# A change to a kernel

A Trainium2 kernel in Tile. Each change is traced through the code before it is run; then its result is given, and at the end why.

## The inputs

The reference program's inputs, by name, type and shape:

~~~text
x: float32 [8, 128, 64, 64]
L0_conv_off_w: float32 [27, 128, 3, 3]
L0_conv_off_b: float32 [27]
L0_conv_w: float32 [128, 128, 3, 3]
L0_conv_b: float32 [128]
L0_conv_gamma: float32 [128]
L0_conv_beta: float32 [128]
L1_conv_gate_w: float32 [4, 128]
L1_conv_gate_b: float32 [4]
L1_conv_gate_bias: float32 [4]
L1_conv_expert_w: float32 [4, 128, 128, 3, 3]
L1_conv_expert_b: float32 [4, 128]
L1_conv_shared_w: float32 [128, 128, 3, 3]
L1_conv_shared_b: float32 [128]
~~~

## The kernel

This version passes the check below. Parts that the changes do not touch are left out, as marked.

~~~python
from contextlib import ExitStack
import concourse.bass as bass
import concourse.tile as tile
from concourse import mybir
from concourse._compat import with_exitstack
from concourse.masks import make_identity
F32 = mybir.dt.float32
I32 = mybir.dt.int32
AF = mybir.ActivationFunctionType
ALU = mybir.AluOpType
AX = mybir.AxisListType
PSUM = bass.MemoryType.PSUM
DRAM = bass.MemoryType.DRAM
P = 128
H = W = 64
HW = H * W
HP = WP = H + 2
TAPS = 9
NT = HW // P
CH = 512
NCH = HW // CH
TPC = CH // P
TH = NT // 2
NQ = HP * WP // P
TQ = 4
MARGIN = WP + 1
NE = 4
TOPK = 2
GN_EPS = 1e-5
BN_EPS = 1e-5
REACH = 2
NR = 2 * REACH + 1
T = 6
Q = T + 2 * REACH
QQ = Q * Q
NT1 = (H + 2) // T
WB = W + 2
ROWPAD = REACH + 1
NQI = H + 2 * ROWPAD
YSTEP = TAPS * WB
XSTEP = TAPS * T
GROW = NR * YSTEP
HROW = NT1 * NR * XSTEP
LATER = 4
WP6 = W + 2 * ROWPAD
# ... lines 46 to 64 left out
):
    nc = tc.nc
    B = x.shape[0]
    const = ctx.enter_context(tc.tile_pool(name="const", bufs=1))
    small = ctx.enter_context(tc.tile_pool(name="small", bufs=2))
    dram = ctx.enter_context(tc.tile_pool(name="dram", bufs=1, space=DRAM))
    ps_s = ctx.enter_context(tc.tile_pool(name="ps_s", bufs=1, space=PSUM))
    gsel = const.tile([P, 32, 4], F32, name="gsel")
# ... lines 73 to 82 left out
    nhalf = const.tile([P, 1], F32, name="nhalf")
    nc.gpsimd.memset(nhalf, -0.5)
    db_sb = const.tile([P, 1], F32, name="db_sb")
    gamma_sb = const.tile([P, 1], F32, name="gamma_sb")
    beta_sb = const.tile([P, 1], F32, name="beta_sb")
    ydram = [dram.tile([P, HW], F32, name=f"yd{b}") for b in range(B)]
    ymv = const.tile([P, 2], F32, name="ymv")
    def rsqrt(dst, var, eps):
        ve = small.tile([P, 1], F32, name="ve")
        nc.vector.tensor_scalar(ve, var, eps, None, ALU.add)
        nc.gpsimd.tensor_tensor(dst, ve, nhalf, ALU.pow)
    def group_affine(stats, scale=None, shift=None):
        mv = small.tile([P, 2], F32, name="mv")
        nc.vector.bn_aggr(mv, stats)
        pm = ps_s.tile([P, 4], F32, name="pm", tag="pss")
        nc.tensor.matmul(pm[:, 0:1], lhsT=gsel, rhs=mv[:, 0:1], start=True, stop=True)
        d = small.tile([P, 1], F32, name="d")
        nc.vector.tensor_tensor(d, mv[:, 0:1], pm[:, 0:1], ALU.subtract)
        e = small.tile([P, 1], F32, name="e")
        nc.vector.scalar_tensor_tensor(e, d, d, mv[:, 1:2], ALU.mult, ALU.add)
        pv = ps_s.tile([P, 4], F32, name="pv", tag="pss")
        nc.tensor.matmul(pv[:, 0:1], lhsT=gsel, rhs=e, start=True, stop=True)
        gm = small.tile([P, 1], F32, name="gm")
        nc.vector.tensor_tensor(gm, mv[:, 0:1], d, ALU.subtract)
        if scale is None:
            scale = small.tile([P, 1], F32, name="scale")
            shift = small.tile([P, 1], F32, name="shift")
        rsqrt(scale, pv[:, 0:1], GN_EPS)
        nc.vector.scalar_tensor_tensor(shift, gm, -1.0, scale, ALU.mult, ALU.mult)
        pooled = small.tile([P, 1], F32, name="pooled")
        nc.vector.tensor_tensor(pooled, d, scale, ALU.mult)
        return scale, shift, pooled
    def clear_border(t):
        nc.gpsimd.memset(t[:, 0, :], 0.0)
        nc.gpsimd.memset(t[:, HP - 1, :], 0.0)
        nc.gpsimd.memset(t[:, 1 : HP - 1, 0:1], 0.0)
        nc.gpsimd.memset(t[:, 1 : HP - 1, WP - 1 : WP], 0.0)
    def padded(pool, name):
        t = pool.tile([P, HP, WP], F32, name=name)
        clear_border(t)
        return t
    rowwise = [dram.tile([27, HW], F32, name=f"rowwise{b}") for b in range(B)]
    colwise = [dram.tile([TAPS, W, H], F32, name=f"colwise{b}") for b in range(B)]
    tables_of = [[dram.tile([NQI * max(GROW, HROW)], F32, name=f"tab{a}{i}") for i in range(2)] for a in "yx"]
    y_table, x_table = ([t[b % 2] for b in range(B)] for t in tables_of)
    steps = const.tile([P, NR], F32, name="steps")
    for r in range(NR):
        nc.gpsimd.memset(steps[:, r : r + 1], float(REACH - r))
    ones_r = const.tile([P, 1], F32, name="ones_r")
    nc.gpsimd.memset(ones_r, 0.0)
    for j in range(4):
        nc.gpsimd.memset(ones_r[32 * j : 32 * j + 18], 1.0)
    most = const.tile([P, B], F32, name="most")
    pads = [const.tile([P, NQI, W], F32, name=f"pad{i}") for i in range(2)]
    count_i = const.tile([1, 1], I32, name="count_i")
    def dense():
        with ExitStack() as st:
            st.enter_context(tc.manual_schedule())
            a1 = st.enter_context(tc.tile_pool(name="d1", bufs=1))
            a2 = st.enter_context(tc.tile_pool(name="d2", bufs=2))
            a3 = st.enter_context(tc.tile_pool(name="d3", bufs=2))
            a6 = st.enter_context(tc.tile_pool(name="d6", bufs=5))
            ps_c = st.enter_context(tc.tile_pool(name="ps_c", bufs=2, space=PSUM))
            ps_q = st.enter_context(tc.tile_pool(name="ps_q", bufs=3, space=PSUM))
            ps_y = st.enter_context(tc.tile_pool(name="ps_y", bufs=1, space=PSUM))
            ps_t = st.enter_context(tc.tile_pool(name="ps_t", bufs=1, space=PSUM))
            picked = [a1.tile([P, NT1, Q, Q], F32, name=f"picked{i}") for i in range(2)]
            for t in pads:
                nc.gpsimd.memset(t[:, 0:ROWPAD], 0.0)
                nc.gpsimd.memset(t[:, ROWPAD + H :], 0.0)
            for t in picked:
                nc.gpsimd.memset(t[:, 0, :, 0:ROWPAD], 0.0)
                nc.gpsimd.memset(t[:, NT1 - 1, :, Q - ROWPAD :], 0.0)
            offw_sb = a1.tile([P, TAPS, 32], F32, name="offw_sb")
            nc.gpsimd.memset(offw_sb[:, :, 27:32], 0.0)
            offu_sb = [a1.tile([P, 3, 32], F32, name=f"offu_sb{i}") for i in range(2)]
            offb_sb = a1.tile([P, 1], F32, name="offb_sb")
            nc.gpsimd.memset(offb_sb, 0.0)
            ident = a1.tile([P, P], F32, name="ident")
            nc.gpsimd.memset(ident, 1.0)
# ... lines 163 to 166 left out
            combos = [a1.tile([P, H // 2, W], F32, name=f"combo{i}") for i in range(2)]
            flat = combos[1].rearrange("p h w -> p (h w)")
            off_y, mask = (
                flat[0:WB, i * YSTEP : (i + 1) * YSTEP].rearrange(
                    "p (u v j) -> p u v j", u=3, v=3
                )
                for i in range(2)
            )
            off_x = flat[0:WB, 2 * YSTEP : 2 * YSTEP + TAPS * (WP6 - 1) + ROWPAD]
            x_wts = [a1.tile([P, NT1, T, TAPS, T], F32, name=f"xwts{i}") for i in range(3)]
            y_wts = [a1.tile([P, T, TAPS, WB], F32, name=f"ywts{i}") for i in range(2)]
            for t in (y_wts[0], x_wts[0]):
                nc.gpsimd.memset(t, 0.0)
            samples = [a1.tile([P, TAPS, T + 2, WB], F32, name=f"samples{i}") for i in range(2)]
            dw_sb = a1.tile([P, TAPS, P], F32, name="dw_sb")
            ystats = a1.tile([P, B, NT1, 6], F32, name="ystats")
            ymvs = a1.tile([P, B, 2], F32, name="ymvs")
            xts, ss = {}, {}
            bands = [(b, j) for b in range(B) for j in range(NT1)]
            def tables(b):
                def pause(n):
                    for _ in range(n):
                        yield
                if b == B:
                    return
                pad = pads[b % 2]
                others = (nc.sync, nc.sync) if b else (nc.scalar, nc.gpsimd)
                for q in range(4):
                    rows = slice(16 * q, 16 * q + 16)
                    nc.sync.dma_start(
                        out=pad[:, ROWPAD + 16 * q : ROWPAD + 16 * q + 16],
                        in_=x[b].rearrange("c (h w) -> c h w", w=W)[:, rows],
                    )
                    yield from pause(5)
                yield from pause(3)
                stats = small.tile([P, NCH, 6], F32, name="stats")
                part = [
                    pad[:, ROWPAD + 8 * c : ROWPAD + 8 * c + 8].rearrange("p h w -> p (h w)")
                    for c in range(NCH)
                ]
# ... lines 207 to 209 left out
                mv = small.tile([P, 2], F32, name="mv")
                nc.vector.bn_aggr(mv, stats)
                yield from pause(3)
                pm = ps_s.tile([P, 4], F32, name="pm", tag="pss")
                nc.tensor.matmul(pm[:, 0:1], lhsT=gsel, rhs=mv[:, 0:1], start=True, stop=True)
                yield from pause(3)
                d = small.tile([P, 1], F32, name="d")
                nc.vector.tensor_tensor(d, mv[:, 0:1], pm[:, 0:1], ALU.subtract)
                ev = small.tile([P, 1], F32, name="e")
                nc.vector.scalar_tensor_tensor(ev, d, d, mv[:, 1:2], ALU.mult, ALU.add)
                gm = small.tile([P, 1], F32, name="gm")
                nc.vector.tensor_tensor(gm, mv[:, 0:1], d, ALU.subtract)
                yield from pause(2)
                pv = ps_s.tile([P, 4], F32, name="pv", tag="pss")
                nc.tensor.matmul(pv[:, 0:1], lhsT=gsel, rhs=ev, start=True, stop=True)
                yield from pause(3)
                ve = small.tile([P, 1], F32, name="ve")
                nc.vector.tensor_scalar(ve, pv[:, 0:1], GN_EPS, None, ALU.add)
                yield from pause(2)
                scale = small.tile([P, 1], F32, name="scale")
                nc.gpsimd.tensor_tensor(scale, ve, nhalf, ALU.pow)
                yield from pause(3)
                shift = small.tile([P, 1], F32, name="shift")
                nc.vector.scalar_tensor_tensor(shift, gm, -1.0, scale, ALU.mult, ALU.mult)
                yield
                for c in range(0, NCH, 2):
                    nc.scalar.activation(part[c], part[c], AF.Identity, bias=shift, scale=scale)
                    nc.vector.tensor_scalar(
                        part[c + 1], part[c + 1], scale, shift, ALU.mult, ALU.add
                    )
                    yield
                yield from pause(2)
                om = a1.tile([P, 2, HW // 4], F32, name="om", tag="om")
# ... lines 243 to 246 left out
                def combine(j):
# ... lines 248 to 251 left out
                    for half in range(2):
                        rows = [
                            pad[:, ROWPAD - 1 + H // 2 * half + i :][:, 0 : H // 2 : 2]
                            for i in (lo, hi)
# ... lines 256 to 262 left out
                weight_of = {
                    0: offw_sb[:, 0:3], 1: offu_sb[0], 2: offu_sb[1], 3: offw_sb[:, 6:9]
                }
                pcs = {}
                def tap(j, kx):
                    if kx == 1:
                        pcs[j] = ps_c.tile([P, CH], F32, name="pc")
                    lo, hi = max(0, 1 - kx), min(W, W + 1 - kx)
                    for q in range(4):
                        nc.tensor.matmul(
                            pcs[j][32 * q : 32 * q + 32].rearrange("p (h w) -> p h w", w=W)[
                                :, :, lo:hi
                            ],
                            lhsT=weight_of[j][:, kx],
                            rhs=combo_of[j][:, 8 * q : 8 * q + 8, lo + kx - 1 : hi + kx - 1],
                            start=(kx == 1), stop=(kx == 2),
                            skip_group_check=True,
                        )
                def taken(j):
                    return pcs.pop(j).rearrange("p (t w) -> p t w", w=W)
                for j in (1, 2):
                    yield from combine(j)
# ... lines 285 to 290 left out
                yield from pause(3)
                nc.scalar.activation(even, taken(1), AF.Identity, bias=offb_sb)
                yield from combine(0)
                yield
# ... lines 295 to 314 left out
                yield
                nc.scalar.copy(omc, omr.rearrange("p (h w) -> p w h", w=W))
                yield from pause(4)
                for j in range(4):
                    nc.sync.dma_start(
                        out=rowwise[b][:, j * HW // 4 : (j + 1) * HW // 4],
                        in_=omr[32 * j : 32 * j + 27],
# ... lines 322 to 326 left out
                nc.vector.tensor_reduce(
                    most[:, b : b + 1], omr, AX.X, ALU.max, apply_absolute_value=True
                )
                if b == 0:
                    for t in (y_wts[1], x_wts[1], x_wts[2]):
                        nc.vector.memset(t, 0.0)
                yield from pause(9)
                for k in range(3):
                    rows = slice(k, k + H)
                    for t, c in ((off_y, 3 * k), (mask, 2 * TAPS + 3 * k)):
                        one = t[rows, 0, k, 0:1]
                        nc.sync.dma_start(
                            out=bass.AP(
                                tensor=one.tensor, offset=one.offset,
                                ap=[list(one.ap[0]), [3 * WB + 1, 3], [1, W]],
                            ),
                            in_=rowwise[b][c : c + 3].rearrange("s (h w) -> h s w", w=W),
                        )
                    one = off_x[rows, k * 3 * (WP6 - 1) + ROWPAD :]
                    others[k % 2].dma_start(
                        out=bass.AP(
                            tensor=one.tensor, offset=one.offset,
                            ap=[list(one.ap[0]), [WP6, 3], [1, H]],
                        ),
                        in_=colwise[b][k::3].rearrange("s w h -> w s h"),
                    )
                yield from pause(14)
                nc.scalar.activation(mask, mask, AF.Sigmoid)
                if b:
                    work = a1.tile([WB, 2, 2, YSTEP], F32, name="work", tag="om")
                    tents = [[work[:, a, i % 2] for i in range(NR)] for a in range(2)]
                else:
                    tents = []
                    for t in samples:
                        flat = t.rearrange("p k r w -> p (k r w)")
                        tents.append(
                            [flat[0:WB, i * YSTEP : (i + 1) * YSTEP] for i in range(NR)]
                        )
                one = off_x[:, ROWPAD:]
                by_bands = bass.AP(
                    tensor=one.tensor, offset=one.offset,
                    ap=[list(one.ap[0]), [T, NT1], [WP6 - 1, TAPS], [1, T]],
                )
                def store(i):
                    r = NR - 1 - i
                    nc.sync.dma_start(
                        out=bass.AP(
                            tensor=y_table[b].tensor,
                            offset=y_table[b].offset + i * GROW + r * YSTEP,
                            ap=[[GROW, WB], [1, YSTEP]],
                        ),
                        in_=tents[0][i],
                    )
                    nc.sync.dma_start(
                        out=bass.AP(
                            tensor=x_table[b].tensor,
                            offset=x_table[b].offset + i * HROW + r * XSTEP,
                            ap=[[HROW, WB], [NR * XSTEP, NT1], [1, XSTEP]],
                        ),
                        in_=tents[1][i].rearrange("p (n k) -> p n k", n=NT1),
                    )
                for i in range(NR):
                    ty, tx = tents[0][i], tents[1][i]
                    step = steps[0:WB, i : i + 1]
                    nc.scalar.activation(
                        tx.rearrange("p (n k j) -> p n k j", n=NT1, j=T), by_bands, AF.Abs, bias=step
                    )
                    dy, at = off_y.rearrange("p u v j -> p (u v j)"), REACH - i
                    nc.vector.tensor_scalar(ty, dy, -1.0, float(1 - at), ALU.mult, ALU.add)
                    yield
                    nc.scalar.activation(tx, tx, AF.Relu, bias=1.0, scale=-1.0)
                    nc.vector.scalar_tensor_tensor(ty, dy, float(1 + at), ty, ALU.add, ALU.min)
                    yield
                    nc.vector.scalar_tensor_tensor(
                        ty, ty, 0.0, mask.rearrange("p u v j -> p (u v j)"), ALU.max, ALU.mult
                    )
                    if i:
                        store(i - 1)
                    yield from pause(2)
                store(NR - 1)
            def load_y(g, r, engine):
                if g >= len(bands):
                    return
                b, j = bands[g]
                engine.dma_start(
                    out=y_wts[g % 2][r * Q : (r + NR) * Q, r].rearrange("p b c -> p (b c)"),
                    in_=bass.AP(
                        tensor=y_table[b].tensor,
                        offset=y_table[b].offset + (T * j + r) * GROW + (NR - 1) * YSTEP,
                        ap=[[GROW - YSTEP, NR], [0, Q], [1, YSTEP]],
                    ),
                )
            def load_x(g, q, engine):
                if g >= len(bands):
                    return
                b, j = bands[g]
                lo, hi = max(0, q - 2 * REACH), min(T, q + 1)
                r = lo - q + 2 * REACH
                engine.dma_start(
                    out=x_wts[g % 3][q:QQ:Q, :, lo:hi].rearrange(
                        "p t a b c -> p t (a b c)"
                    ),
                    in_=bass.AP(
                        tensor=x_table[b].tensor,
                        offset=x_table[b].offset + q * HROW + (j * NR + r) * XSTEP,
                        ap=[[0, Q], [T * HROW, NT1], [1, (hi - lo) * XSTEP]],
                    ),
                )
            def pick(g):
                b, j = bands[g]
                rows = pads[b % 2][:, T * j : T * j + Q]
                one = rows[:, 0:1, T - ROWPAD : T - ROWPAD + 1]
                nc.scalar.copy(
                    picked[g % 2][:, 1 : NT1 - 1],
                    bass.AP(
                        tensor=one.tensor, offset=one.offset,
                        ap=[list(one.ap[0]), [T, NT1 - 2], [W, Q], [1, Q]],
                    ),
                )
                for t, x0, n0 in ((0, ROWPAD, 0), (NT1 - 1, 0, W - Q + ROWPAD)):
                    nc.scalar.copy(
                        picked[g % 2][:, t, :, x0 : x0 + Q - ROWPAD],
                        rows[:, :, n0 : n0 + Q - ROWPAD],
                    )
            def pixels(g):
                xts[g] = a2.tile([P, NT1, P], F32, name="xt")
                for c0 in range(0, NT1, 4):
                    n = min(4, NT1 - c0)
                    pt = ps_t.tile([P, 4, P], F32, name="pt")
                    for c in range(n):
                        nc.tensor.transpose(
                            pt[0:QQ, c],
                            picked[g % 2][:, c0 + c].rearrange("p y x -> p (y x)"),
                            ident,
                        )
                        if c % 2 or c == n - 1:
                            yield
                    nc.scalar.copy(xts[g][0:QQ, c0 : c0 + n], pt[0:QQ, 0:n])
                    yield
                    yield
            def weights(n):
                if n >= len(bands) * NT1:
                    return
                g, c = divmod(n, NT1)
                s = a6.tile([P, TAPS, T, T], F32, name="s")
                nc.vector.tensor_tensor(
                    s[0:QQ],
                    x_wts[g % 3][0:QQ, c].rearrange("p a k r -> p k r a"),
                    y_wts[g % 2][0:QQ, :, :, T * c : T * c + T].rearrange("p r k a -> p k r a"),
                    ALU.mult,
                )
                ss[n] = s
            def sample(n):
                g, c = divmod(n, NT1)
                pq = ps_q.tile([P, TAPS, T, T], F32, name="pq")
                nc.tensor.matmul(
                    pq.rearrange("p k r a -> p (k r a)"),
                    lhsT=xts[g][0:QQ, c],
                    rhs=ss.pop(n)[0:QQ].rearrange("p k r a -> p (k r a)"),
                    start=True, stop=True,
                )
                nc.scalar.copy(samples[g % 2][:, :, 2 : T + 2, T * c : T * c + T], pq)
            def conv(g, i, py):
                b, j = bands[g]
                ky, kx = 2 - i // 3, i % 3
                n = 3 * kx + ky
                first = 0 if j else 2
                nc.tensor.matmul(
                    py[:, first:],
                    lhsT=dw_sb[:, 3 * ky + kx],
                    rhs=samples[g % 2][:, n, first + ky : T + ky, kx : kx + W],
                    start=(i == 0), stop=(i == TAPS - 1),
                )
            def finish(g, py):
                b, j = bands[g]
                first = 0 if j else 2
                y = a3.tile([P, T, W], F32, name="y")
                nc.scalar.activation(y[:, first:], py[:, first:], AF.Identity, bias=db_sb)
                yield
                flat = y[:, first:].rearrange("p h w -> p (h w)")
                nc.vector.bn_stats(ystats[:, b, j, :], flat)
                yield
                yield
                r0 = T * j - 2 + first
                nc.sync.dma_start(out=ydram[b][:, r0 * W : (T * j - 2 + T) * W], in_=flat)
            LOADS = 17
            made, later = tables(0), tables(1)
            for _ in range(LOADS):
                next(made)
            nc.sync.dma_start(out=offw_sb[:, :, 0:27], in_=off_w)
            for j in range(4):
                nc.sync.dma_start(
                    out=offb_sb[32 * j : 32 * j + 27], in_=off_b.rearrange("a s -> s a")
                )
            def reach():
                near = a1.tile([P, B], F32, name="near")
                nc.vector.tensor_scalar(near, most, float(REACH), None, ALU.is_lt)
                pn = ps_s.tile([P, B], F32, name="pn", tag="pss")
                nc.tensor.matmul(pn[0:1], lhsT=ones_r, rhs=near, start=True, stop=True)
                count = a1.tile([1, 1], F32, name="count")
                nc.vector.tensor_reduce(count, pn[0:1], AX.X, ALU.add)
                nc.vector.tensor_copy(count_i, count)
            u1, u2 = offu_sb
            nc.gpsimd.tensor_tensor(u2, offw_sb[:, 0:3], offw_sb[:, 6:9], ALU.add)
            nc.gpsimd.tensor_tensor(u1, u2, offw_sb[:, 3:6], ALU.add)
            nc.gpsimd.tensor_tensor(u2, u2, offw_sb[:, 3:6], ALU.subtract)
            for u in offu_sb:
                nc.gpsimd.tensor_scalar(u, u, 0.5, None, ALU.mult)
            nc.sync.dma_start(out=dw_sb, in_=dw)
            for t, src in ((db_sb, db), (gamma_sb, gamma), (beta_sb, beta)):
                nc.sync.dma_start(out=t, in_=src)
            for _ in range(LOADS):
                next(later)
# ... lines 540 to 543 left out
            for q in range(Q):
                load_x(0, q, (nc.sync, nc.scalar, nc.gpsimd)[q % 3])
            for r in range(T):
                load_y(1, r, nc.gpsimd)
            for q in range(Q):
                load_x(1, q, nc.sync)
            for g in range(2):
                pick(g)
            for _ in pixels(0):
                pass
            AHEAD = 3
# ... lines 555 to 557 left out
            for g in range(len(bands) + 1):
                b, j = bands[g] if g < len(bands) else (B, 0)
                if g:
                    py = ps_y.tile([P, T, W], F32, name="py")
                if j == NT1 - 2:
                    for _ in made:
                        pass
                    made = tables(b + 2) if b + 2 < B else iter(())
                turned = pixels(g + 1) if g + 1 < len(bands) else iter(())
                for c in range(NT1):
                    if g < len(bands):
                        n = g * NT1 + c
                        weights(n + AHEAD)
                        sample(n)
                        if c < 2:
                            load_x(g + 2, 2 * c, nc.gpsimd)
                            load_x(g + 2, 2 * c + 1, nc.gpsimd)
                        elif c < NT1 - AHEAD:
                            load_x(g + 2, c + 2, nc.gpsimd)
                        else:
                            for r in range(2 * (c - NT1 + AHEAD), 2 * (c - NT1 + AHEAD) + 2):
                                load_y(g + 2, r, nc.gpsimd)
                    next(ended, None)
                    if c == 1 and j:
                        nc.scalar.copy(
                            samples[g % 2][:, :, 0:2], samples[(g - 1) % 2][:, :, T : T + 2]
                        )
                    if g and c > 1:
                        conv(g - 1, c - 2, py)
                    next(turned, None)
                    for _ in range(1 + (c % 3 == 2)):
                        next(made, None)
                    if c == 5 and g + 2 < len(bands):
                        pick(g + 2)
                    if c == 7 and j == 1 and b:
# ... lines 593 to 595 left out
                for _ in turned:
                    pass
                xts.pop(g - 1, None)
                if g:
                    ended = finish(g - 1, py)
# ... lines 601 to 603 left out
            mstats = a1.tile([P, 6], F32, name="mstats")
            nc.vector.bn_stats(mstats, ymvs[:, :, 0])
            vsum = a1.tile([P, 1], F32, name="vsum")
            nc.vector.tensor_reduce(vsum, ymvs[:, :, 1], AX.X, ALU.add)
            nc.vector.bn_aggr(ymv, mstats)
            nc.vector.scalar_tensor_tensor(
                ymv[:, 1:2], vsum, 1.0 / B, ymv[:, 1:2], ALU.mult, ALU.add
            )
    def general():
        with ExitStack() as st:
            a1 = st.enter_context(tc.tile_pool(name="g1", bufs=1))
            a2 = st.enter_context(tc.tile_pool(name="g2", bufs=2))
            gp = st.enter_context(tc.tile_pool(name="gp", bufs=8))
            ap4 = st.enter_context(tc.tile_pool(name="ap4", bufs=4))
            gdram = st.enter_context(tc.tile_pool(name="gdram", bufs=1, space=DRAM))
            ps_o = st.enter_context(tc.tile_pool(name="ps_o", bufs=1, space=PSUM))
            ps_x = st.enter_context(tc.tile_pool(name="ps_x", bufs=1, space=PSUM))
            ps_t = st.enter_context(tc.tile_pool(name="ps_t", bufs=2, space=PSUM))
            ps_y = st.enter_context(tc.tile_pool(name="ps_y", bufs=2, space=PSUM))
            ystats = a1.tile([P, B * NCH, 6], F32, name="ystats")
            ident = a1.tile([P, P], F32, name="ident")
            make_identity(nc, ident)
            offw_sb = a1.tile([P, TAPS, 27], F32, name="offw_sb")
            nc.sync.dma_start(out=offw_sb, in_=off_w)
            pad = padded(a1, "pad")
            nc.sync.dma_start(
                out=pad[:, 1 : H + 1, 1 : W + 1], in_=x[0].rearrange("c (h w) -> c h w", w=W)
            )
            base = a1.tile([P, NT, 27], F32, name="base")
            gi = a1.tile([P, NT, 3, 3], I32, name="gi", tag="fl_i")
            bb = a1.tile([P, 27], F32, name="bb")
            nc.sync.dma_start(out=bb, in_=off_b.partition_broadcast(P))
            for half in range(2):
                rows = slice(64 * half, 64 * half + 64)
                nc.gpsimd.iota(
                    gi[rows], pattern=[[2, NT], [1, 3], [0, 3]], base=half - 1, channel_multiplier=0
                )
            nc.vector.tensor_copy(base[:, :, 0:9], gi.rearrange("p t a b -> p t (a b)"))
            gj = a1.tile([P, NT, 3, 3], I32, name="gj", tag="fl_i")
            for half in range(2):
                rows = slice(64 * half, 64 * half + 64)
                nc.gpsimd.iota(
                    gj[rows], pattern=[[0, NT], [0, 3], [1, 3]], base=-1, channel_multiplier=1
                )
            nc.vector.tensor_copy(base[:, :, 9:18], gj.rearrange("p t a b -> p t (a b)"))
# ... lines 649 to 652 left out
            tables = [gdram.tile([MARGIN + HP * WP, 4 * P], F32, name=f"table{i}") for i in range(2)]
            views = [t.rearrange("r (s c) -> r s c", c=P) for t in tables]
            rest = HP * WP - NQ * P
            zeros = a1.tile([MARGIN, P], F32, name="zeros")
# ... lines 657 to 665 left out
            dw_sb = a1.tile([P, TAPS, P], F32, name="dw_sb")
            nc.sync.dma_start(out=dw_sb, in_=dw)
            def prepare(b, made):
# ... lines 669 to 672 left out
                stats = small.tile([P, NCH, 6], F32, name="stats")
# ... lines 674 to 680 left out
                wts = a2.tile([P, NT, TAPS, 4], F32, name="wts")
                idx = a2.tile([P, NT, TAPS], I32, name="idx")
                for h in range(2):
                    po = ps_o.tile([P, TH, 27], F32, name="po")
                    for c in range(TH // TPC):
                        pc = ps_o.tile([27, CH], F32, name="pc")
# ... lines 687 to 696 left out
                        oc = a2.tile([27, CH], F32, name="oc", bufs=1)
# ... lines 698 to 704 left out
                    om = a1.tile([P, TH, 27], F32, name="om")
# ... lines 706 to 710 left out
                    fl_i = a1.tile([P, TH, 18], I32, name="fl_i")
                    nc.vector.tensor_copy(fl_i, pos)
                    fl = a1.tile([P, TH, 18], F32, name="fl")
                    nc.vector.tensor_copy(fl, fl_i)
                    up = a1.tile([P, TH, 18], F32, name="up")
# ... lines 716 to 720 left out
                    lin = a1.tile([P, TH, TAPS], F32, name="lin")
# ... lines 722 to 725 left out
                    wy = a1.tile([P, TH, 18], F32, name="wy")
# ... lines 727 to 739 left out
                for q in range(0, NQ, TQ):
                    n = min(TQ, NQ - q)
                    tq = a2.tile([P, TQ, P], F32, name="tq")
                    for q4 in range(0, n, 4):
                        n4 = min(4, n - q4)
                        px = ps_x.tile([P, 4, P], F32, name="px")
# ... lines 746 to 756 left out
            def sample(b, wts, idx, between):
                for g in range(NCH):
                    py = ps_y.tile([P, CH], F32, name="py")
                    for k in range(TAPS):
                        pt = ps_t.tile([P, TPC, P], F32, name="pt")
                        for j in range(TPC):
                            t = g * TPC + j
                            quad = gp.tile([P, 4 * P], F32, name="quad")
                            nc.gpsimd.indirect_dma_start(
                                out=quad,
                                out_offset=None,
                                in_=tables[b % 2],
                                in_offset=bass.IndirectOffsetOnAxis(ap=idx[:, t, k : k + 1], axis=0),
                            )
                            acc = ap4.tile([P, P], F32, name="acc")
                            nc.scalar.activation(
                                acc, quad[:, 0:P], AF.Copy, scale=wts[:, t, k, 0:1]
                            )
                            for s in range(1, 4):
                                nc.vector.scalar_tensor_tensor(
                                    acc, quad[:, s * P : (s + 1) * P], wts[:, t, k, s : s + 1], acc,
                                    ALU.mult, ALU.add,
                                )
                            nc.tensor.transpose(pt[:, j, :], acc, ident)
                        val = ap4.tile([P, CH], F32, name="val", bufs=2)
                        nc.scalar.copy(val, pt.rearrange("p j c -> p (j c)"))
                        nc.tensor.matmul(
                            py, lhsT=dw_sb[:, k, :], rhs=val, start=(k == 0), stop=(k == TAPS - 1)
                        )
                    y = a2.tile([P, CH], F32, name="yg")
                    nc.scalar.activation(y, py, AF.Identity, bias=db_sb)
                    nc.vector.bn_stats(ystats[:, b * NCH + g, :], y)
                    nc.sync.dma_start(out=ydram[b][:, g * CH : (g + 1) * CH], in_=y)
                    next(between, None)
                    next(between, None)
# ... lines 792 to 800 left out
    def layer1():
        yscale = small.tile([P, 1], F32, name="yscale")
        rsqrt(yscale, ymv[:, 1:2], BN_EPS)
        nc.vector.tensor_tensor(yscale, yscale, gamma_sb, ALU.mult)
        yshift = small.tile([P, 1], F32, name="yshift")
        nc.vector.tensor_tensor(yshift, ymv[:, 0:1], yscale, ALU.mult)
        nc.vector.tensor_tensor(yshift, beta_sb, yshift, ALU.subtract)
        with ExitStack() as st:
            st.enter_context(tc.manual_schedule())
            b1 = st.enter_context(tc.tile_pool(name="b1", bufs=1))
            b2 = st.enter_context(tc.tile_pool(name="b2", bufs=2))
            ps_m = st.enter_context(tc.tile_pool(name="ps_m", bufs=7, space=PSUM))
            NG = 4
            TR = H // 2 // NG
            ident = b1.tile([P, P], F32, name="ident")
# ... lines 816 to 820 left out
            lower = b1.tile([P, NE, NE], F32, name="lower")
# ... lines 822 to 829 left out
            x1s = inside[0], b1.tile([P, HW], F32, name="x1")
            xts = inside[1], b1.tile([P, HW], F32, name="xt")
            def load(b):
                if b >= B:
                    return
                x1, xt = x1s[b % 2], xts[b % 2]
                for q in range(4):
                    part = slice(q * HW // 4, (q + 1) * HW // 4)
                    nc.sync.dma_start(out=x1[:, part], in_=ydram[b][:, part])
                    nc.sync.dma_start(out=xt[:, part], in_=x[b, :, part])
                loaded[b] = x1, xt
            load(0)
            sw_sb = b1.tile([P, TAPS, P], F32, name="sw_sb")
            ew_sb = b1.tile([P, NE, TAPS, P], F32, name="ew_sb")
            gw_sb = b1.tile([P, NE], F32, name="gw_sb")
            gb_sb = b1.tile([P, NE], F32, name="gb_sb")
            gbias_sb = b1.tile([P, NE], F32, name="gbias_sb")
            eb_sb = b1.tile([P, NE], F32, name="eb_sb")
            sb_sb = b1.tile([P, 1], F32, name="sb_sb")
# ... lines 849 to 859 left out
            def prepare(b, made):
                x1, xt = loaded.pop(b)
                stats = small.tile([P, NCH, 6], F32, name="stats")
# ... lines 863 to 873 left out
                mv = small.tile([P, 2], F32, name="mv")
                nc.vector.bn_aggr(mv, stats)
                yield
                pm = ps_s.tile([P, 4], F32, name="pm", tag="pss")
                nc.tensor.matmul(pm[:, 0:1], lhsT=gsel, rhs=mv[:, 0:1], start=True, stop=True)
                yield
                d = small.tile([P, 1], F32, name="d")
                nc.vector.tensor_tensor(d, mv[:, 0:1], pm[:, 0:1], ALU.subtract)
                ev = small.tile([P, 1], F32, name="e")
                nc.vector.scalar_tensor_tensor(ev, d, d, mv[:, 1:2], ALU.mult, ALU.add)
                gm = small.tile([P, 1], F32, name="gm")
                nc.vector.tensor_tensor(gm, mv[:, 0:1], d, ALU.subtract)
                yield
                pv = ps_s.tile([P, 4], F32, name="pv", tag="pss")
                nc.tensor.matmul(pv[:, 0:1], lhsT=gsel, rhs=ev, start=True, stop=True)
                yield
                scale = small.tile([P, 1], F32, name="scale")
                rsqrt(scale, pv[:, 0:1], GN_EPS)
                yield
                shift = small.tile([P, 1], F32, name="shift")
                nc.vector.scalar_tensor_tensor(shift, gm, -1.0, scale, ALU.mult, ALU.mult)
                pooled = small.tile([P, 1], F32, name="pooled")
                nc.vector.tensor_tensor(pooled, d, scale, ALU.mult)
                inv = small.tile([P, 1], F32, name="inv")
                nc.vector.reciprocal(inv, scale)
                def normalise(c):
                    nc.scalar.activation(
                        pad2[:, 1 + 8 * c : 9 + 8 * c, 1 : W + 1],
                        x1[:, c * CH : (c + 1) * CH].rearrange("p (h w) -> p h w", w=W),
                        AF.Identity, bias=shift, scale=scale,
                    )
                yield
                pg = ps_s.tile([P, NE], F32, name="pg", tag="pss")
# ... lines 907 to 911 left out
                score = small.tile([P, NE], F32, name="score")
# ... lines 913 to 916 left out
                biased = small.tile([P, NE], F32, name="biased")
# ... lines 918 to 920 left out
                ahead = small.tile([P, NE, NE], F32, name="ahead")
                nc.vector.tensor_tensor(ahead, others, mine, ALU.is_equal)
                nc.vector.tensor_tensor(ahead, ahead, lower, ALU.mult)
                more = small.tile([P, NE, NE], F32, name="more")
# ... lines 925 to 928 left out
                rank = small.tile([P, NE], F32, name="rank")
                nc.vector.tensor_reduce(rank, ahead, AX.X, ALU.add)
                wd = small.tile([P, NE], F32, name="wd")
# ... lines 932 to 934 left out
                tot = small.tile([P, 1], F32, name="tot")
# ... lines 936 to 938 left out
                mb = small.tile([P, NE], F32, name="mb")
                nc.vector.tensor_tensor(mb, eb_sb, wd, ALU.mult)
                bmix = small.tile([P, 1], F32, name="bmix")
# ... lines 942 to 945 left out
                vs = [b1.tile([P, 4 * TR, WP], F32, name="v", bufs=6) for _ in range(NG)]
# ... lines 947 to 959 left out
                wmix = b2.tile([P, 3, 3, P], F32, name="wmix")
                u1 = b2.tile([P, 3, P], F32, name="u1")
                u2 = b2.tile([P, 3, P], F32, name="u2")
# ... lines 963 to 998 left out
            for b in range(B):
# ... lines 1000 to 1002 left out
                for g in range(NG):
                    yo = b2.tile([P, TR, 2, W], F32, name="yo")
                    part = {}
                    def collect(j, pc, g=g, b=b, yo=yo, part=part, bmix=bmix):
                        if j == 1:
                            part["t"] = b2.tile([P, TR, W], F32, name="t1")
                            nc.scalar.activation(part["t"], pc, AF.Identity, bias=bmix, scale=0.5)
                        elif j == 2:
                            for name, sign in (("s", 0.5), ("d", -0.5)):
                                part[name] = b2.tile([P, TR, W], F32, name=name + "12")
# ... lines 1013 to 1017 left out
                        else:
# ... lines 1019 to 1023 left out
                            )
                    def product(j, kx, pc):
                        rows = {
                            0: slice(0, 2 * TR, 2), 1: slice(2 * TR, 3 * TR),
                            2: slice(3 * TR, 4 * TR), 3: slice(1, 2 * TR, 2),
                        }[j]
                        nc.tensor.matmul(
                            pc, lhsT=us[j][:, kx], rhs=vs[g][:, rows, kx : kx + W],
                            start=(kx == 0), stop=(kx == 2),
                        )
                    order = (1, 2, 0, 3)
                    pcs = {}
                    if b == g == 0:
                        pcs = {j: ps_m.tile([P, TR, W], F32, name="pc") for j in order}
# ... lines 1038 to 1040 left out
                    for j in order:
                        pc = pcs.get(j)
                        if pc is None:
                            pc = ps_m.tile([P, TR, W], F32, name="pc")
# ... lines 1045 to 1062 left out
def kernel(**inputs):
# ... lines 1064 to 1071 left out
    rows = list(range(0, 18, 2)) + list(range(1, 18, 2)) + list(range(18, 27))
# ... lines 1073 to 1075 left out
        ("off_w", taps(a["L0_off_w"])[rows].transpose(1, 2, 0)),
# ... lines 1077 to 1091 left out
    for name, v in laid:
        v = _np.ascontiguousarray(v)
        arrays[f"in_{name}_dram"] = v
        args.append(
            nc.dram_tensor(
# ... lines 1097 to 1099 left out
    args.append(
        nc.dram_tensor(
# ... lines 1102 to 1109 left out
~~~

## The check

Each version is built for the chip and then run in the instruction-level simulator with its race detector on. The run must end, and the outputs must be finite and agree with the reference within bounds. A version can fail by a data race, a semaphore race, a deadlock, NaN or inf, wrong values, a read of memory that it has not written, or a refusal by the build. The simulator fills memory that was never written with NaN and refuses most reads of bytes that still belong to an earlier tile. Tile gives a tile its slot at its first write; tiles of one tag take their slots in the order in which the code first writes them, while other ready work may be reordered; a deadlock over slots is found when the kernel is built. The race detector takes semaphore waits and drains, with what follows from them, as order. Queue order serves between TensorE's matmuls and transposes, except in the row-tile case below; on another engine it does not order a compute instruction's write after an earlier compute instruction's read, whatever the distance. It also counts as data races, when nothing orders them, two engines on one PSUM bank and 32-partition quadrant, reads included; two matmuls from different row tiles of one tiling mode into one bank and quadrant; and two Pool instructions in which different Q7 cores both read or both write the same 16 partitions, the cores being counted from each operand's start partition. A wait on an engine's compute instruction covers its earlier compute instructions. Most reads of SBUF or PSUM bytes last written under another tensor's name are refused, padding included.

## Change 1, to the kernel above

~~~diff
--- before.py
+++ after.py
@@ -172,12 +172,17 @@
                 )
                 for i in range(2)
             )
+            tent_y = combos[0].rearrange("p h w -> p (h w)")[0:WB, 0:YSTEP]
             off_x = flat[0:WB, 2 * YSTEP : 2 * YSTEP + TAPS * (WP6 - 1) + ROWPAD]
-            x_wts = [a1.tile([P, NT1, T, TAPS, T], F32, name=f"xwts{i}") for i in range(3)]
-            y_wts = [a1.tile([P, T, TAPS, WB], F32, name=f"ywts{i}") for i in range(2)]
+            x_wts = [a1.tile([P, NT1, T, T, TAPS], F32, name=f"xwts{i}") for i in range(3)]
+            y_wts = [a1.tile([P, T, 3, WB, 3], F32, name=f"ywts{i}") for i in range(2)]
             for t in (y_wts[0], x_wts[0]):
                 nc.gpsimd.memset(t, 0.0)
-            samples = [a1.tile([P, TAPS, T + 2, WB], F32, name=f"samples{i}") for i in range(2)]
+            samples = [a1.tile([P, T + 2, 3, WB, 3], F32, name=f"samples{i}") for i in range(2)]
+            for t in samples:
+                ends = t.rearrange("p r y w x -> p (r y) (w x)")
+                nc.gpsimd.memset(ends[:, 3 * T :, 0:2], 0.0)
+                nc.gpsimd.memset(ends[:, 3 * T :, 3 * WB - 2 :], 0.0)
             dw_sb = a1.tile([P, TAPS, P], F32, name="dw_sb")
             ystats = a1.tile([P, B, NT1, 6], F32, name="ystats")
             ymvs = a1.tile([P, B, 2], F32, name="ymvs")
@@ -332,21 +337,21 @@
                         nc.vector.memset(t, 0.0)
                 yield from pause(9)
                 for k in range(3):
-                    rows = slice(k, k + H)
+                    rows = slice(2 - k, 2 - k + H)
                     for t, c in ((off_y, 3 * k), (mask, 2 * TAPS + 3 * k)):
-                        one = t[rows, 0, k, 0:1]
+                        one = t[rows, 0, k, 2:3]
                         nc.sync.dma_start(
                             out=bass.AP(
                                 tensor=one.tensor, offset=one.offset,
-                                ap=[list(one.ap[0]), [3 * WB + 1, 3], [1, W]],
+                                ap=[list(one.ap[0]), [3 * WB - 1, 3], [1, W]],
                             ),
                             in_=rowwise[b][c : c + 3].rearrange("s (h w) -> h s w", w=W),
                         )
-                    one = off_x[rows, k * 3 * (WP6 - 1) + ROWPAD :]
+                    one = off_x[rows, k * (WP6 - 1) + ROWPAD + 2 :]
                     others[k % 2].dma_start(
                         out=bass.AP(
                             tensor=one.tensor, offset=one.offset,
-                            ap=[list(one.ap[0]), [WP6, 3], [1, H]],
+                            ap=[list(one.ap[0]), [3 * (WP6 - 1) - 1, 3], [1, H]],
                         ),
                         in_=colwise[b][k::3].rearrange("s w h -> w s h"),
                     )
@@ -358,14 +363,14 @@
                 else:
                     tents = []
                     for t in samples:
-                        flat = t.rearrange("p k r w -> p (k r w)")
+                        flat = t.rearrange("p r y w x -> p (r y w x)")
                         tents.append(
                             [flat[0:WB, i * YSTEP : (i + 1) * YSTEP] for i in range(NR)]
                         )
                 one = off_x[:, ROWPAD:]
                 by_bands = bass.AP(
                     tensor=one.tensor, offset=one.offset,
-                    ap=[list(one.ap[0]), [T, NT1], [WP6 - 1, TAPS], [1, T]],
+                    ap=[list(one.ap[0]), [T, NT1], [1, T], [WP6 - 1, TAPS]],
                 )
                 def store(i):
                     r = NR - 1 - i
@@ -389,16 +394,20 @@
                     ty, tx = tents[0][i], tents[1][i]
                     step = steps[0:WB, i : i + 1]
                     nc.scalar.activation(
-                        tx.rearrange("p (n k j) -> p n k j", n=NT1, j=T), by_bands, AF.Abs, bias=step
+                        tx.rearrange("p (n j k) -> p n j k", n=NT1, j=T), by_bands, AF.Abs, bias=step
                     )
                     dy, at = off_y.rearrange("p u v j -> p (u v j)"), REACH - i
-                    nc.vector.tensor_scalar(ty, dy, -1.0, float(1 - at), ALU.mult, ALU.add)
+                    nc.vector.tensor_scalar(tent_y, dy, -1.0, float(1 - at), ALU.mult, ALU.add)
                     yield
                     nc.scalar.activation(tx, tx, AF.Relu, bias=1.0, scale=-1.0)
-                    nc.vector.scalar_tensor_tensor(ty, dy, float(1 + at), ty, ALU.add, ALU.min)
+                    nc.vector.scalar_tensor_tensor(
+                        tent_y, dy, float(1 + at), tent_y, ALU.add, ALU.min
+                    )
                     yield
                     nc.vector.scalar_tensor_tensor(
-                        ty, ty, 0.0, mask.rearrange("p u v j -> p (u v j)"), ALU.max, ALU.mult
+                        ty.rearrange("p (v j u) -> p v j u", v=3, u=3),
+                        tent_y.rearrange("p (u v j) -> p v j u", u=3, v=3), 0.0,
+                        mask.rearrange("p u v j -> p v j u"), ALU.max, ALU.mult,
                     )
                     if i:
                         store(i - 1)
@@ -409,7 +418,7 @@
                     return
                 b, j = bands[g]
                 engine.dma_start(
-                    out=y_wts[g % 2][r * Q : (r + NR) * Q, r].rearrange("p b c -> p (b c)"),
+                    out=y_wts[g % 2][r * Q : (r + NR) * Q, r].rearrange("p a b c -> p (a b c)"),
                     in_=bass.AP(
                         tensor=y_table[b].tensor,
                         offset=y_table[b].offset + (T * j + r) * GROW + (NR - 1) * YSTEP,
@@ -468,33 +477,49 @@
                 if n >= len(bands) * NT1:
                     return
                 g, c = divmod(n, NT1)
-                s = a6.tile([P, TAPS, T, T], F32, name="s")
+                s = a6.tile([P, 3 * T, T, 3], F32, name="s")
                 nc.vector.tensor_tensor(
                     s[0:QQ],
-                    x_wts[g % 3][0:QQ, c].rearrange("p a k r -> p k r a"),
-                    y_wts[g % 2][0:QQ, :, :, T * c : T * c + T].rearrange("p r k a -> p k r a"),
+                    x_wts[g % 3][0:QQ, c].rearrange("p a r (y x) -> p (r y) a x", x=3),
+                    y_wts[g % 2].rearrange("p r y a x -> p (r y) a x")[
+                        0:QQ, :, T * c : T * c + T
+                    ],
                     ALU.mult,
                 )
                 ss[n] = s
             def sample(n):
                 g, c = divmod(n, NT1)
-                pq = ps_q.tile([P, TAPS, T, T], F32, name="pq")
+                j = bands[g][1]
+                def asked(t, m0):
+                    m1, k0, k1 = m0 + 3 * T, 0, 3 * T
+                    if j == 0:
+                        m0 += 2
+                    if j == NT1 - 1:
+                        m1 -= 2
+                    if c == 0:
+                        k0 += 2
+                    if c == NT1 - 1:
+                        k1 -= 2
+                    return t[:, m0:m1, k0:k1]
+                pq = ps_q.tile([P, 3 * T, 3 * T], F32, name="pq")
                 nc.tensor.matmul(
-                    pq.rearrange("p k r a -> p (k r a)"),
+                    asked(pq, 0),
                     lhsT=xts[g][0:QQ, c],
-                    rhs=ss.pop(n)[0:QQ].rearrange("p k r a -> p (k r a)"),
+                    rhs=asked(ss.pop(n)[0:QQ].rearrange("p m a x -> p m (a x)"), 0),
                     start=True, stop=True,
                 )
-                nc.scalar.copy(samples[g % 2][:, :, 2 : T + 2, T * c : T * c + T], pq)
+                rows = samples[g % 2].rearrange("p r y w x -> p (r y) (w x)")
+                nc.scalar.copy(
+                    asked(rows[:, :, 3 * T * c : 3 * T * (c + 1)], 6), asked(pq, 0)
+                )
             def conv(g, i, py):
                 b, j = bands[g]
                 ky, kx = 2 - i // 3, i % 3
-                n = 3 * kx + ky
                 first = 0 if j else 2
                 nc.tensor.matmul(
                     py[:, first:],
                     lhsT=dw_sb[:, 3 * ky + kx],
-                    rhs=samples[g % 2][:, n, first + ky : T + ky, kx : kx + W],
+                    rhs=samples[g % 2][:, first + ky : T + ky, 2 - ky, kx : kx + W, 2 - kx],
                     start=(i == 0), stop=(i == TAPS - 1),
                 )
             def finish(g, py):
@@ -513,11 +538,20 @@
             made, later = tables(0), tables(1)
             for _ in range(LOADS):
                 next(made)
-            nc.sync.dma_start(out=offw_sb[:, :, 0:27], in_=off_w)
+            raw = combos[0].rearrange("p h w -> p (h w)")
+            raw_w = raw[:, 0 : TAPS * 27].rearrange("p (k s t) -> p k s t", s=3, t=TAPS)
+            raw_b = raw[0:1, TAPS * 27 : TAPS * 27 + 27].rearrange("p (s t) -> p s t", t=TAPS)
+            nc.sync.dma_start(out=raw_w.rearrange("p k s t -> p k (s t)"), in_=off_w)
+            nc.sync.dma_start(out=raw_b.rearrange("p s t -> p (s t)"), in_=off_b)
+            reversed_w = offw_sb[:, :, 0:27].rearrange("p k (s t) -> p k s t", t=TAPS)
+            offb_row = raw[0:1, TAPS * 30 : TAPS * 33]
+            reversed_b = offb_row.rearrange("p (s t) -> p s t", t=TAPS)
+            for k in range(TAPS):
+                nc.scalar.copy(reversed_w[:, :, :, k], raw_w[:, :, :, TAPS - 1 - k])
+            for k in range(TAPS):
+                nc.scalar.copy(reversed_b[:, :, k], raw_b[:, :, TAPS - 1 - k])
             for j in range(4):
-                nc.sync.dma_start(
-                    out=offb_sb[32 * j : 32 * j + 27], in_=off_b.rearrange("a s -> s a")
-                )
+                nc.sync.dma_start(out=offb_sb[32 * j : 32 * j + 27], in_=offb_row)
             def reach():
                 near = a1.tile([P, B], F32, name="near")
                 nc.vector.tensor_scalar(near, most, float(REACH), None, ALU.is_lt)
@@ -580,7 +614,7 @@
                     next(ended, None)
                     if c == 1 and j:
                         nc.scalar.copy(
-                            samples[g % 2][:, :, 0:2], samples[(g - 1) % 2][:, :, T : T + 2]
+                            samples[g % 2][:, 0:2], samples[(g - 1) % 2][:, T : T + 2]
                         )
                     if g and c > 1:
                         conv(g - 1, c - 2, py)
~~~

### Trace

1. The hunks, in order.
   - Setup: `tent_y` is a view of `combos[0]`, partitions 0-65, elements 0-593. `x_wts` becomes [NT1,T,T,TAPS], `y_wts` [T,3,WB,3], `samples` [T+2,3,WB,3]. Pool memsets clear the ends of sample rows 18-23.
   - Offset DMAs: shifts `2 - k`, steps `3 * WB - 1` and `3 * (WP6 - 1) - 1`.
   - Tents: `by_bands` dims are swapped; the y tent is built in `tent_y` and permuted into `ty`.
   - `load_y`, `weights`, `sample` (through `asked`), `conv`: new index order.
   - Offset weights and bias: loaded raw into `combos[0]`, reversed by ScalarE copies, bias spread by DMA.
   - The two-row carry copy takes the new layout.

2. Sizes. `samples` was 9·8·66 = 4752 elements and is 8·3·66·3 = 4752. `x_wts` keeps 11·6·54, `y_wts` 6·594, `s` and `pq` 324. `pq` is 1296 bytes, inside one 2 KiB bank. No tile is added, so space does not grow.

3. Is the tap order consistent? The copies `reversed_w[:, :, :, k], raw_w[:, :, :, TAPS - 1 - k]` make channel t carry tap 8-t in each group of nine. Channel 3k+s is thus tap ky=2-k, kx=2-s. The `off_y` DMA puts it on partitions h+2-k = h+ky, at u=s, v=k, j=2-s+w = w+kx: offset `t[rows, 0, k, 2:3]`, then 197 per s, one plane less one column. `ty` is then written as `(v j u)`, which is y=2-ky, column, x=2-kx, the order of `y_wts`. `conv` reads `2 - ky`, `kx : kx + W`, `2 - kx` with `dw_sb[:, 3 * ky + kx]`. These agree.

4. The x side. `colwise[b][k::3]` gives channels 3s+k, so kx=2-k, ky=2-s. The partition is w+2-k = w+kx. The column is k·69 + 5 + s·206 + h = (3s+k)·69 + 3 + (2-s) + h, so position 3s+k is (y x) and the row shift is ky. The largest index is 138+5+412+63 = 618, below the 624 of `off_x`. `by_bands` goes to 3+60+5+552 = 620. `tx` as `(n j k)` stores 54 elements per band as row then tap; `x_wts` holds a, r, tap. That matches, and the `load_x` runs of `(hi - lo) * XSTEP` remain right.

5. Is the product in `weights` legal? In x, r steps 9 and y steps 3, so `(r y)` is one step of 3, count 18; a steps 54, x steps 1. In y, r steps 594 and y 198, so again one dim of 18. Each operand has three free dims for `tensor_tensor`. Both inputs start at partition 0, so the Trainium skill's VectorE page, with its hazard for SBUF inputs in different quadrants, raises nothing here.

6. Does the permuting `scalar_tensor_tensor` have too many dims? The Trainium skill's page on scalar operands says the three-3-D-pattern form has no immediates, and this instruction has an immediate 0.0. Counting real dims: `ty` as v j u has steps 198, 3, 1, so v and j merge to step 3, count 198. `tent_y` has 66, 1, 198 and merges to step 1, count 198, then u at 198. `mask` has the same steps. Two dims suffice for all three operands, with the same counts 198 and 3. Whether the builder merges them cannot be read from the printed lines; nothing printed forces a refusal.

7. Unwritten bytes in the carry copy? `samples[(g - 1) % 2][:, T : T + 2]` reads (r y) rows 18-23, all 198 columns. `sample` with c=0 starts at column 2; with c=10 it ends before column 196. Columns 0-1 and 196-197 of rows 18-23 come from `ends[:, 3 * T :, 0:2]` and `3 * WB - 2 :`. Do the tents overwrite them? Five tents take elements 0-2969, rows 0-14; row 18 begins at 3564. Band g-1 is never the last of its image when j>0, so its rows 22-23 are written. The copy's source is complete.

8. Unwritten bytes in `conv`? Columns read: kx=0 has x=2, first column 2; kx=2 has x=0, last column 3·65 = 195. Rows for j=0: ky=0 starts at 2·3+2 = 8, and `asked` skips m 0-1, so writing starts at row 8. The last band reads at most row 7·3+0 = 21; it writes rows 6-21. A middle band, j=5, writes 6-23 and takes 0-5 from the carry. `conv` also never reads outside what `asked` writes. The matmul, its `rhs` and the PSUM read share one cut, so no stale PSUM is read.

9. Who writes `combos[0]`? The raw DMAs fill 0-242 on all partitions and 243-269 on partition 0; copies read those and fill 270-296, which four DMAs read. `combine` comes later, since 17 calls of `tables` reach only the loads. All accesses go under the name of that tile. `tent_y` is written by `tensor_scalar` before it is read.

10. Does reusing `tent_y` for five steps race? The next `tensor_scalar` writes what the previous `scalar_tensor_tensor` read on VectorE, and queue order does not count. Tile records write-after-read dependencies and emits the wait; the kernel already relies on that at `u2`, read for `u1` and then rewritten on Pool. Could the second image's `combine` overwrite it midway? Lines 540-543 are left out. In the main loop, `for _ in made` drains one generator before the next is made, so the printed part holds.

11. The bias DMA: destination [27,1], source [1,27]. Is the shape mismatch refused? `load_y` already pairs [50,594] with [5,10,594], so equal counts with unequal shapes are accepted there. Partition comes from dim 0 on both sides: 27 partitions to write, one to read. Element order agrees.

12. Remaining operands. The carry copy has four free dims but is contiguous; `nc.vector.memset(t, 0.0)` on `x_wts` already passes such a shape. New Pool memsets all start at partition 0, so cores match partitions. `conv` moves columns at step 3 in fp32, element-aligned. `general` loads its own unreversed `off_w`, so it is unaffected.

13. Weighing. No certain fault was found. The riskiest new read is the carry copy's end columns, closed by the memsets `ends[:, 3 * T :, ...]`. What stays open is the dim count of the permuted `scalar_tensor_tensor`, which would be a build refusal. The forecast is a pass.

Verdict before the run: it passes the check (chance of passing: 78 in 100).

### Result

The version passed the check. It also gave the right result on a Trainium2 chip.

## Why change 1 passed

A near version read memory that it had not written, or went out of bounds:

~~~text
RuntimeError: Attempt to read data for sbuf tensor samples0_174 (id: 32) accessed memory that's partially uninitialized
~~~

From that version to this one:

~~~diff
--- before.py
+++ after.py
@@ -180,4 +180,8 @@
                 nc.gpsimd.memset(t, 0.0)
             samples = [a1.tile([P, T + 2, 3, WB, 3], F32, name=f"samples{i}") for i in range(2)]
+            for t in samples:
+                ends = t.rearrange("p r y w x -> p (r y) (w x)")
+                nc.gpsimd.memset(ends[:, 3 * T :, 0:2], 0.0)
+                nc.gpsimd.memset(ends[:, 3 * T :, 3 * WB - 2 :], 0.0)
             dw_sb = a1.tile([P, TAPS, P], F32, name="dw_sb")
             ystats = a1.tile([P, B, NT1, 6], F32, name="ystats")
~~~

The easiest place to break is the carry copy, `samples[g % 2][:, 0:2], samples[(g - 1) % 2][:, T : T + 2]`. It reads all 198 columns of `(r y)` rows 18 to 23. `asked` now trims what `sample` writes: `k0 += 2` at c = 0 leaves columns 0-1 out, and `k1 -= 2` at the last c stops before column 196. The tents, which borrow `samples` for the first image, reach only element 2969, inside row 14, while row 18 starts at 3564. So only the two memsets on `ends[:, 3 * T :, 0:2]` and `ends[:, 3 * T :, 3 * WB - 2 :]` write those columns before the first carry.

The near version lacks exactly these lines and was refused with "Attempt to read data for sbuf tensor samples0_174 ... partially uninitialized". The message does not name the reading instruction; the carry copy for j = 1, which reads `samples[0]`, is the likely one, since `conv` starts at column 2 for kx = 0 and ends at column 195 for kx = 2. The rule, that unwritten memory may as a rule not be read, comes from the check and the message. The values at these ends are not used by `conv`; the memsets only make the copied bytes defined.

The trace in hindsight. The forecast was right. Step 7 decided it: it named the carry copy, recounted the trimmed columns and closed them with the memsets, which is what the near version's refusal confirms. Step 8 rightly showed that `conv` stays inside the written columns; its sentence that `conv` never reads outside what `asked` writes is too wide, since for j > 0 `conv` also reads rows 2, 4 and 5, which the carry copy writes. Step 6 left open whether the builder takes the permuted `scalar_tensor_tensor`, and step 11 argued only from `load_y` that the [27,1] from [1,27] bias DMA is accepted; the passing build and run settle both. Step 10 rested partly on left-out lines and on Tile's tracking of the reused `tent_y`; the run raised no race there.

To carry over. When a change trims what a producer writes, list every reader of the whole buffer, bulk carry copies included, and find the line that first writes the trimmed bytes.
